# A change to a kernel

A Trainium2 kernel in raw Bass. Each change is traced through the code before it is run; then its result is given, and at the end why.

## The inputs

From the reference program:

~~~python
kernel_name = 'mk_xattn_ffn_d1_seqx_r2_6e24f9'
~~~

The reference program's inputs, by name, type and shape:

~~~text
x: float32 [16, 512, 1024]
ctx_512: float32 [16, 512, 256]
L0_xattn_Wc: float32 [1024, 1024]
L0_xattn_bc: float32 [1024]
L0_ffn_gate_kernel: float32 [1024, 32]
L0_ffn_gate_proj: float32 [32, 1024, 384]
L0_ffn_up_proj: float32 [32, 1024, 384]
L0_ffn_down_proj: float32 [32, 384, 1024]
~~~

## The kernel

This version passes the check below. Parts that the changes do not touch are left out, as marked.

~~~python
import concourse.bass as bass
from concourse import mybir
from contextlib import ExitStack
F32 = mybir.dt.float32
F32R = mybir.dt.float32r
BF16 = mybir.dt.bfloat16
I32 = mybir.dt.int32
U32 = mybir.dt.uint32
ALU = mybir.AluOpType
ACT = mybir.ActivationFunctionType
AX = mybir.AxisListType
P = 128
EPS = 1e-5
TOP_K = 8
HEAD_DIM = 64
GROUP_HEADS = 4
# ... lines 17 to 21 left out
def wait(eng, sem, value):
    if isinstance(value, int) and value <= 0:
        return
    eng.wait_ge(sem, value)
class Chain:
    def __init__(self, eng, sem, before):
        self.eng, self.sem, self.before, self.n = eng, sem, before, 0
    def then(self, instruction):
        instruction.then_inc(self.sem, 1)
        self.n += 1
        self.eng.wait_ge(self.sem, self.before + self.n)
def moe_block(nc, x, ctx_in, Wc, bc, gate_w, gate_proj, up_proj, down_proj, out):
    B, S, D = x.shape
    CD = ctx_in.shape[2]
    E, _, M = gate_proj.shape
    T = B * S
# ... lines 38 to 40 left out
    SC = S // P
    H = D // HEAD_DIM
    G = H // GROUP_HEADS
    HALF = 512
    NH = D // HALF
    TILES = T // P
# ... lines 47 to 55 left out
    assert CD == G * HEAD_DIM and TC * P == 512 and S == 512 and QUARTERS == 4
# ... lines 57 to 64 left out
    with top:
        def sb(ctx, name, shape, dt):
            return ctx.enter_context(nc.sbuf_tensor(name, shape, dt))
        def sem(name):
            return top.enter_context(nc.semaphore(name))
        banks = [top.enter_context(nc.psum_tensor(f"bank{n}", [P, 512], F32)) for n in range(8)]
# ... lines 71 to 73 left out
        attention_mem = ExitStack()
        with attention_mem:
# ... lines 76 to 80 left out
            gate_sb = sb(attention_mem, "gate_sb", [P, DC, E], F32)
            bias_row = sb(attention_mem, "bias_row", [P, D], F32)
            iota_e = sb(attention_mem, "iota_e", [P, E], F32)
            token_id = sb(attention_mem, "token_id", [P, 1], F32)
            setup_stage(nc, sb, sem, banks, Wc, bc, gate_w, xn_dram, table, out, ident, ident_r, before_bf,
                        ones_bf, gate_sb, bias_row, iota_e, token_id, slot_base, expert_base, WcT_hi, WcT_lo,
                        D=D, DC=DC, E=E, T=T, TABLE_ROWS=TABLE_ROWS)
            x_t = [sb(attention_mem, f"x_t{n}", [P, D], F32) for n in range(SC)]
            xn = sb(attention_mem, "xn", [P, D], F32)
            xq = sb(attention_mem, "xq", [P, H, 2, HEAD_DIM], F32R)
            qT = [sb(attention_mem, f"qT{n}", [P, H, P], F32R) for n in range(2)]
            ctx_sb = sb(attention_mem, "ctx_sb", [P, TC, CD], F32)
            v = sb(attention_mem, "v", [P, TC, G, 2, HEAD_DIM], F32R)
            kT = sb(attention_mem, "kT", [P, G, 512], F32R)
            kT_swapped = sb(attention_mem, "kT_swapped", [P, G, 512], F32R)
            probs = [sb(attention_mem, f"probs{n}", [P, 512], F32) for n in range(4)]
            pT_hi = [sb(attention_mem, f"pT_hi{n}", [P, TC, GROUP_HEADS, P], F32R) for n in range(2)]
# ... lines 98 to 104 stand in the diff
            x2 = sb(attention_mem, "x2", [P, D], F32)
            xn2 = sb(attention_mem, "xn2", [P, D], F32)
            xn2T = sb(attention_mem, "xn2T", [P, DC, P], F32)
            neg_max = sb(attention_mem, "neg_max", [P, H], F32)
            row_sum = sb(attention_mem, "row_sum", [P, H], F32)
            row_inv = sb(attention_mem, "row_inv", [P, BLOCK], F32)
            inv_turned = [sb(attention_mem, f"inv_turned{n}", [P, BLOCK], F32) for n in range(2)]
            bn1 = sb(attention_mem, "bn1", [P, 2, 6], F32)
            mv1 = sb(attention_mem, "mv1", [P, 2], F32)
            ln1 = sb(attention_mem, "ln1", [P, 8], F32)
            bn2 = sb(attention_mem, "bn2", [P, 2, 6], F32)
            mv2 = sb(attention_mem, "mv2", [P, 2], F32)
            ln2 = sb(attention_mem, "ln2", [P, 8], F32)
            VAR, ROOT, ERR, ROOT2, SCALE, SHIFT = range(6)
            NEWTON_STEPS = 3
            FACTOR_STEPS = 2 + 2 * NEWTON_STEPS
            ROOT_SEED = float(0x5f3759df)
# ... lines 122 to 131 left out
            chosen = sb(attention_mem, "chosen", [P, E], BF16)
            pos = sb(attention_mem, "pos", [P, E], F32)
            slot_i = sb(attention_mem, "slot_i", [P, TOP_K], I32)
            entry = sb(attention_mem, "entry", [P, TOP_K, 2], I32)
            S_BANK, PT_BANK, O_BANK, MISC = banks[0:2], banks[2:4], banks[4:6], banks[6:8]
            x_in = [sem(f"x_in{s}") for s in range(SC)]
            ctx_loaded = sem("ctx_loaded")
            x2_stored = sem("x2_stored")
            xn2_stored = sem("xn2_stored")
            table_written = sem("table_written")
            ln1_chain, stats1, pool1_chain, ln1_ready = sem("ln1_chain"), sem("stats1"), sem("pool1_chain"), sem("ln1_ready")
            xn_ready, xq_hi_ready, xq_ready, xbias_ready = sem("xn_ready"), sem("xq_hi_ready"), sem("xq_ready"), sem("xbias_ready")
            qt_done, qt_copied = sem("qt_done"), sem("qt_copied")
            vhi_ready, vlo_ready, kt_done = sem("vhi_ready"), sem("vlo_ready"), sem("kt_done")
            kt_copied, kts_copied = sem("kt_copied"), sem("kts_copied")
            scores_done, max_ready, exp_ready = sem("scores_done"), sem("max_ready"), sem("exp_ready")
            inverse_turned = sem("inverse_turned")
# ... lines 149 to 155 stand in the diff
            pool2_chain, ln2_ready, xn2_ready = sem("pool2_chain"), sem("ln2_ready"), sem("xn2_ready")
            xt2_done, xt2_copied, router_done, logits_copied = sem("xt2_done"), sem("xt2_copied"), sem("router_done"), sem("logits_copied")
            top_ready, topexp_ready, chosen_ready, rank_done = sem("top_ready"), sem("topexp_ready"), sem("chosen_ready"), sem("rank_done")
            rank_copied, entry_ready = sem("rank_copied"), sem("entry_ready")
            fence = {n: sem(f"fence_{n}") for n in ("dve", "pool", "sp")}
            BACK_STEPS = 12
            AHEAD = 3
            INVERT = {4 * g + 2: g for g in range(G)}
            OUT_SUM = {0: (1, 2), 4: (1, 3), 8: (0, 0), 12: (0, 1)}
            OUT_SPLIT = {h + 1: back_group for h, back_group in OUT_SUM.items()}
            PROJECT = {1: ((0, 0, 2),), 2: ((0, 2, 4),), 3: ((0, 4, 6),), 4: ((1, 0, 2),), 5: ((1, 2, 5),),
                       6: ((0, 6, 8),), 7: ((1, 5, 8),)}
            NEXT_STATS, NEXT_NORM, NEXT_SPLIT, NEXT_QUERIES = (1, 2), 5, 6, (9, 10, 11, 12)
            RESIDUAL, STATS2, NORM2, TRANSPOSE2, ROUTER = (7, 8), (8, 9), 12, (13, 14), 15
            CHOOSE, RANKS, PLACE = (0, 1), 3, (3, 5)
            SCATTERS = {7: (0,), 8: (1,), 9: (2,), 12: (3,), 13: (4,), 14: (5,), 15: (6, 7)}
            FIRST_TILE_VALUES, FIRST_TILE_KEYS = {0: 2, 4: 3}, {2: 2, 6: 3}
            LAST_TILE_VALUES, LAST_TILE_KEYS = {8: 0, 12: 1}, {10: 0, 14: 1}
            class Tile:
                def __init__(self, b, s):
                    self.b, self.s, self.i = b, s, b * SC + s
                    known = isinstance(b, int)
                    self.back1 = not (known and self.i < 1)
                    self.back2 = not (known and self.i < 2)
                    self.next = not (known and self.i == TILES - 1)
                    if s < SC - 1:
# ... lines 182 to 184 left out
            def all_tiles(eng, tile):
                for s in range(SC):
                    tile(Tile(0, s))
                with eng.Fori(1, B - 1) as b:
                    for s in range(SC):
                        tile(Tile(b, s))
                for s in range(SC):
                    tile(Tile(B - 1, s))
            def values_and_keys_at(t, h):
# ... lines 194 to 196 left out
                if t.s == SC - 1 and t.next:
# ... lines 198 to 201 left out
            def _(sp):
# ... lines 203 to 207 left out
                def load_ctx(b):
                    wait(sp, vlo_ready, G * b)
                    sp.dma_start(ctx_sb[:, :, :], ctx_v[:, bass.ds(b, 1), :, :].rearrange("p b c d -> p (b c) d")
                                 ).then_inc(ctx_loaded, 16)
                def load_x(i, s):
                    wait(sp, x2_ready, 2 * (i - SC) + 2)
                    sp.dma_start(x_t[s][:, :], x_rows[bass.ds(i * P, P), :]).then_inc(x_in[s], 16)
                def hold(semaphore, value):
                    sp.wait_ge(semaphore, value)
                    sp.sem_inc(fence["sp"], 1)
                def widen_inverse(i, g):
                    n = G * i + g
                    hold(inverse_turned, n + 1)
# ... lines 221 to 225 left out
                    hold(inverse_stored, 64 * n + 64)
                    wait(sp, onorm_ready, n - 1)
                    for r in range(2):
                        sp.dma_start(inv_wide[g % 2][HEAD_DIM * r:HEAD_DIM * (r + 1), :, :],
                                     inv_dram[g % 2].rearrange("(a two) q -> two a q", two=2)[r:r + 1, :, :].to_broadcast([HEAD_DIM, 2, P])
                                     ).then_inc(inverse_wide, 16)
                def tile(t):
                    if not (isinstance(t.i, int) and t.i >= TILES - 2):
                        load_x(t.i + 2, (t.s + 2) % SC)
# ... lines 235 to 238 left out
                    for g in range(G):
# ... lines 240 to 244 left out
                store(TILES - 2)
                store(TILES - 1)
                sp.wait_ge(x2_stored, 16 * TILES)
                sp.wait_ge(xn2_stored, 16 * TILES)
            @block.gpsimd
            def _(pool):
                def hold(semaphore, value):
                    if isinstance(value, int) and value <= 0:
                        return
                    pool.wait_ge(semaphore, value)
                    pool.sem_inc(fence["pool"], 1)
                def factors(f, mv, scale, chain, before, signal):
                    def column(n):
                        return f[:, n:n + 1]
                    count = before
                    def step(instruction):
# ... lines 261 to 263 left out
                        hold(chain, count)
                    step(pool.tensor_scalar(column(VAR), mv[:, 1:2], EPS, None, ALU.add))
                    step(pool.tensor_scalar(column(ROOT).bitcast(I32), column(VAR).bitcast(I32), -0.5, ROOT_SEED, ALU.mult, ALU.add))
                    at, to, grown = ROOT, ROOT2, 1.0
                    for n in range(NEWTON_STEPS):
                        step(pool.tensor_scalar(column(ERR), column(at), column(at), column(VAR), ALU.mult, ALU.mult))
                        step(pool.tensor_scalar(column(to), column(ERR), -3.0 * grown * grown, column(at), ALU.add, ALU.mult))
                        at, to, grown = to, at, -2.0 * grown ** 3
                    pool.tensor_scalar(column(SCALE), column(at), scale / grown, None, ALU.mult).then_inc(signal, 1)
                    pool.tensor_scalar(column(SHIFT), mv[:, 0:1], column(at), -scale / grown, ALU.mult, ALU.mult).then_inc(signal, 1)
                def factors1(i):
                    hold(stats1, i + 1)
                    hold(xn_ready, i)
                    factors(ln1, mv1, HEAD_DIM ** -0.5, pool1_chain, FACTOR_STEPS * i, ln1_ready)
                def queries_lo(i, s):
                    hold(xq_hi_ready, i + 1)
                    pool.tensor_tensor(xq[:, :, 1, :], xn[:, :].rearrange("p (h d) -> p h d", d=HEAD_DIM),
                                       xq[:, :, 0, :].bitcast(F32), ALU.subtract).then_inc(xq_ready, 1)
                    pool.tensor_tensor(x_t[s][:, :], x_t[s][:, :], bias_row[:, :], ALU.add).then_inc(xbias_ready, 1)
                def factors2(j):
# ... lines 284 to 291 stand in the diff
                    pool.tensor_tensor(o_norm[:, :, :], o_sum[:, :, :], inv_wide[g % 2][:, :, :], ALU.mult
                                       ).then_inc(onorm_ready, 1)
                def scatter(j, ks):
                    if ks[0] == 0:
                        hold(entry_ready, j + 1)
                    for k in ks:
                        pool.indirect_dma_start(
                            out=table, out_offset=bass.IndirectOffsetOnAxis(ap=slot_i[:, k:k + 1], axis=0),
                            in_=entry[:, k, :], in_offset=None, bounds_check=TABLE_ROWS - 1, oob_is_err=True,
                        ).then_inc(table_written, 16)
# ... lines 302 to 308 stand in the diff
                            queries_lo(t.i + 1, t.next_s)
                        if h in SCATTERS and t.back2:
                            hold(pthi_copied, H * t.i + h + 1)
                            scatter(t.i - 2, SCATTERS[h])
                        if h == 10 and t.back1:
                            factors2(t.i - 1)
                factors1(0)
# ... lines 316 to 322 stand in the diff
                pool.wait_ge(table_written, 16 * TOP_K * TILES)
            @block.scalar
            def _(act):
                def normalise1(i, s):
                    act.wait_ge(ln1_ready, 2 * i + 2)
                    wait(act, xq_ready, i)
                    act.activation(xn[:, :], x_t[s][:, :], ACT.Identity, bias=ln1[:, SHIFT:SHIFT + 1], scale=ln1[:, SCALE:SCALE + 1]
                                   ).then_inc(xn_ready, 1)
                def queries_hi(i):
                    act.wait_ge(xn_ready, i + 1)
                    wait(act, qt_done, 4 * i)
                    act.activation(xq[:, :, 0, :], xn[:, :].rearrange("p (h d) -> p h d", d=HEAD_DIM), ACT.Copy
                                   ).then_inc(xq_hi_ready, 1)
                def copy_queries(i, s, n):
                    act.wait_ge(qt_done, 4 * i + n + 1)
                    act.activation(qT[s % 2][:, 4 * n:4 * n + 4, :], MISC[n % 2][:, :].rearrange("p (h t) -> p h t", h=4),
                                   ACT.Copy).then_inc(qt_copied, 1)
                def values_hi(b, g):
                    act.wait_ge(ctx_loaded, 16 * b + 16)
                    wait(act, pv_done, G * (SC * b - 1) + g + 1)
                    act.activation(v[:, :, g, 0, :], ctx_sb[:, :, g * HEAD_DIM:(g + 1) * HEAD_DIM], ACT.Copy
                                   ).then_inc(vhi_ready, 1)
                def copy_keys(b, g):
                    act.wait_ge(kt_done, G * b + g + 1)
                    act.activation(kT[:, g, :], O_BANK[g % 2][:, :], ACT.Copy).then_inc(kt_copied, 1)
                def exponent(i, h):
                    act.wait_ge(max_ready, H * i + h + 1)
                    wait(act, pt_done, H * i + h - 3)
                    if h % GROUP_HEADS == 0:
                        wait(act, inverse_ready, G * (i - 1) + h // GROUP_HEADS + 1)
                    act.activation(probs[h % 4][:, :], S_BANK[h % 2][:, :], ACT.Exp, bias=neg_max[:, h:h + 1],
                                   accum_out=row_sum[:, h:h + 1]).then_inc(exp_ready, 1)
                def copy_probs_hi(i, h):
                    g, k = divmod(h, GROUP_HEADS)
                    act.wait_ge(pt_done, H * i + h + 1)
                    if k == 0:
# ... lines 359 to 368 stand in the diff
                        wait(act, wo_done, NH * i)
                    act.activation(oT_hi[:, 2 * g:2 * g + 2, :], o_norm[:, :, :], ACT.Copy).then_inc(othi_ready, 1)
                def normalise2(j):
                    act.wait_ge(ln2_ready, 2 * j + 2)
                    wait(act, xn2_stored, 16 * j)
                    wait(act, xt2_done, 2 * j)
                    act.activation(xn2[:, :], x2[:, :], ACT.Identity, bias=ln2[:, SHIFT:SHIFT + 1], scale=ln2[:, SCALE:SCALE + 1]
                                   ).then_inc(xn2_ready, 1)
                def copy_xn2(j, n):
                    act.wait_ge(xt2_done, 2 * j + n + 1)
                    if n == 0:
                        wait(act, router_done, j)
                    act.activation(xn2T[:, 4 * n:4 * n + 4, :], MISC[n][:, :].rearrange("p (c t) -> p c t", c=4),
                                   ACT.Copy).then_inc(xt2_copied, 1)
                def top_exponent(j):
                    act.wait_ge(top_ready, j + 1)
                    wait(act, entry_ready, j)
                    act.activation(top_e[:, :], top_v[:, :], ACT.Exp, bias=neg_top[:, :], accum_out=top_s[:, :]
                                   ).then_inc(topexp_ready, 1)
# ... lines 388 to 400 stand in the diff
                            if is_values:
                                values_hi(b, g)
                            else:
                                copy_keys(b, g)
                        if h == CHOOSE[0] and t.back2:
                            top_exponent(i - 2)
                        if h == NEXT_NORM and t.next:
                            normalise1(i + 1, t.next_s)
                        if h == NEXT_SPLIT and t.next:
                            queries_hi(i + 1)
                        if h in NEXT_QUERIES and t.next:
                            copy_queries(i + 1, t.next_s, NEXT_QUERIES.index(h))
                        if h == NORM2 and t.back1:
                            normalise2(i - 1)
                        if h in TRANSPOSE2 and t.back1:
                            copy_xn2(i - 1, TRANSPOSE2.index(h))
                values_hi(0, 0)
                values_hi(0, 1)
                normalise1(0, 0)
                queries_hi(0)
                copy_keys(0, 0)
                copy_keys(0, 1)
                for n in range(4):
                    copy_queries(0, 0, n)
                for h in range(AHEAD):
                    exponent(0, h)
# ... lines 427 to 433 stand in the diff
                    copy_xn2(TILES - 1, n)
                top_exponent(TILES - 1)
            @block.vector
            def _(dve):
                def statistics(n, sum_chain, before, bn, mv, rows, signal):
                    dve.bn_stats(bn[:, n, :], rows[:, n * HALF:(n + 1) * HALF]).then_inc(sum_chain, 1)
                    if n == 1:
                        dve.wait_ge(sum_chain, before + 2)
                        dve.sem_inc(fence["dve"], 1)
                        dve.bn_aggr(mv[:, :], bn[:, :, :]).then_inc(signal, 1)
                def statistics1(i, s, n):
                    if n == 0:
                        dve.wait_ge(x_in[s], (i - s) * (16 // SC) + 16)
                        wait(dve, ln1_ready, 2 * i)
                    statistics(n, ln1_chain, 2 * i, bn1, mv1, x_t[s], stats1)
                def values_lo(b, g):
                    dve.wait_ge(vhi_ready, G * b + g + 1)
                    dve.tensor_tensor(v[:, :, g, 1, :], ctx_sb[:, :, g * HEAD_DIM:(g + 1) * HEAD_DIM],
                                      v[:, :, g, 0, :].bitcast(F32), ALU.subtract).then_inc(vlo_ready, 1)
                def copy_keys_swapped(b, g):
                    dve.wait_ge(kt_copied, G * b + g + 1)
                    for to, at in ((0, HEAD_DIM), (HEAD_DIM, 0)):
                        dve.tensor_copy(kT_swapped[to:to + HEAD_DIM, g, :], O_BANK[g % 2][at:at + HEAD_DIM, :]
                                        ).then_inc(kts_copied, 1)
                def maximum(i, h):
                    dve.wait_ge(scores_done, H * i + h + 1)
                    dve.tensor_reduce(neg_max[:, h:h + 1], S_BANK[h % 2][:, :], AX.X, ALU.max, negate=True
                                      ).then_inc(max_ready, 1)
                def invert(i, g):
                    heads = slice(GROUP_HEADS * g, GROUP_HEADS * (g + 1))
                    dve.wait_ge(exp_ready, H * i + GROUP_HEADS * (g + 1))
                    dve.reciprocal(row_inv[:, heads], row_sum[:, heads]).then_inc(inverse_ready, 1)
                    dve.wait_ge(inverse_ready, G * i + g + 1)
                    wait(dve, inverse_stored, 64 * (G * i + g - 1))
                    dve.transpose(inv_turned[g % 2][:, :], row_inv[:, :]).then_inc(inverse_turned, 1)
                def copy_probs_lo(i, h):
                    g, k = divmod(h, GROUP_HEADS)
# ... lines 471 to 483 stand in the diff
                                      ALU.subtract).then_inc(otlo_ready, 1)
                def residual(j, n, s):
                    cols = slice(n * HALF, (n + 1) * HALF)
                    dve.wait_ge(wo_done, NH * j + n + 1)
                    if n == 0:
                        dve.wait_ge(xbias_ready, j + 1)
                        wait(dve, x2_stored, 16 * j)
                        wait(dve, xn2_ready, j)
                    dve.tensor_tensor(x2[:, cols], MISC[n][:, :], x_t[s][:, cols], ALU.add).then_inc(x2_ready, 1)
                def statistics2(j, n):
                    if n == 0:
                        wait(dve, ln2_ready, 2 * j)
                    dve.wait_ge(x2_ready, 2 * j + n + 1)
                    statistics(n, ln2_chain, 2 * j, bn2, mv2, x2, stats2)
                def copy_logits(j):
                    dve.wait_ge(router_done, j + 1)
                    dve.tensor_copy(logits[:, :], MISC[0][:, 0:E]).then_inc(logits_copied, 1)
# ... lines 501 to 509 left out
                def mark(j):
# ... lines 511 to 513 left out
                    with nc.allow_low_precision(reason="a sum of one 1 at most"):
                        dve.tensor_reduce(chosen[:, :], hot[:, :, :].rearrange("p k e -> p e k"), AX.X, ALU.add
                                          ).then_inc(chosen_ready, 1)
                    assert chain.n == 1
                def place(j):
                    chain = Chain(dve, back_chain, BACK_STEPS * j + 4)
                    dve.wait_ge(rank_done, j + 1)
                    chain.then(dve.tensor_tensor(pos[:, :], MISC[1][:, 0:E], slot_base[:, :], ALU.add))
                    chain.then(dve.tensor_tensor(slot_base[:, :], MISC[1][:, E:2 * E], slot_base[:, :], ALU.add))
# ... lines 523 to 526 left out
                    with nc.allow_low_precision(reason="one whole number below 2 ** 24 and zeros, summed in float32"):
                        chain.then(dve.tensor_reduce(slot_i[:, :], hot_pos[:, :, :], AX.X, ALU.add))
                    assert chain.n == 4
                def enter(j):
                    chain = Chain(dve, back_chain, BACK_STEPS * j + 8)
                    chain.then(dve.tensor_copy(entry[:, :, 0], token_id[:, :].to_broadcast([P, TOP_K])))
                    chain.then(dve.tensor_scalar(token_id[:, :], token_id[:, :], float(P), None, ALU.add))
                    dve.wait_ge(topexp_ready, j + 1)
                    chain.then(dve.reciprocal(top_inv[:, :], top_s[:, :]))
                    chain.then(dve.tensor_scalar(entry[:, :, 1].bitcast(F32), top_e[:, :], top_inv[:, :], None, ALU.mult))
                    dve.sem_inc(entry_ready, 1)
                    assert chain.n == 4
                def tile(t):
                    i = t.i
                    for h in range(H):
                        if h == CHOOSE[0] and t.back2:
                            copy_logits(i - 2)
                        if h + AHEAD < H:
                            maximum(i, h + AHEAD)
                        elif t.next:
                            maximum(i + 1, h + AHEAD - H)
                        if h in INVERT:
                            invert(i, INVERT[h])
                        if t.back2:
                            if h == CHOOSE[0]:
                                choose(i - 2)
# ... lines 553 to 560 stand in the diff
                            if is_values:
                                values_lo(b, g)
                            else:
                                copy_keys_swapped(b, g)
                        if t.back2:
                            if h == PLACE[0]:
                                place(i - 2)
                            if h == PLACE[1]:
                                enter(i - 2)
                        if h in NEXT_STATS and t.next:
                            statistics1(i + 1, t.next_s, NEXT_STATS.index(h))
                        if t.back1 and h in RESIDUAL:
                            residual(i - 1, RESIDUAL.index(h), (t.s - 1) % SC)
                        if t.back1 and h in STATS2:
                            statistics2(i - 1, STATS2.index(h))
                dve.memset(row_inv[:, :], 0.0)
                for n in range(2):
                    statistics1(0, 0, n)
                values_lo(0, 0)
                values_lo(0, 1)
                copy_keys_swapped(0, 0)
                copy_keys_swapped(0, 1)
                for h in range(AHEAD):
                    maximum(0, h)
                all_tiles(dve, tile)
# ... lines 586 to 592 stand in the diff
                for n in range(2):
                    statistics2(TILES - 1, n)
                for step in (copy_logits, choose, mark, place, enter):
                    step(TILES - 1)
            @block.tensor
            def _(pe):
                def transpose_queries(i, n):
                    pe.wait_ge(xq_ready, i + 1)
                    if n >= 2:
                        pe.wait_ge(qt_copied, 4 * i + n - 1)
                    elif isinstance(i, int) and i == 1:
                        pe.wait_ge(qt_copied, n + 3)
                    else:
                        wait(pe, x2_ready, 2 * (i - 2) + n + 1)
                    for k in range(4):
                        last = nc.tensor.transpose(MISC[n % 2][:, k * P:(k + 1) * P].bitcast(F32R),
                                                   xq[:, 4 * n + k, :, :].rearrange("p two d -> p (two d)"), ident_r[:, :])
# ... lines 610 to 616 stand in the diff
                    last.then_inc(kt_done, 1)
                def scores(b, s, i, h):
                    g = h // GROUP_HEADS
                    if h % 4 == 0:
                        pe.wait_ge(qt_copied, 4 * i + h // 4 + 1)
                    if h % 4 == 0 and s == 0:
                        pe.wait_ge(kt_copied, G * b + g + 1)
                        pe.wait_ge(kts_copied, 2 * (G * b + g + 1))
                    wait(pe, exp_ready, H * i + h - 1)
                    nc.tensor.matmul(S_BANK[h % 2][:, :], qT[s % 2][:, h, :], kT[:, g, :], start=True, stop=False)
                    nc.tensor.matmul(S_BANK[h % 2][:, :], qT[s % 2][:, h, :], kT_swapped[:, g, :], start=False, stop=True
                                     ).then_inc(scores_done, 1)
                def transpose_probs(i, h):
                    pe.wait_ge(exp_ready, H * i + h + 1)
                    wait(pe, ptlo_copied, H * i + h - 1)
                    for c in range(TC):
                        last = nc.tensor.transpose(PT_BANK[h % 2][:, c * P:(c + 1) * P], probs[h % 4][:, c * P:(c + 1) * P],
                                                   ident[:, :])
                    last.then_inc(pt_done, 1)
# ... lines 636 to 642 stand in the diff
                        elif s == SC - 1 and g >= 2 and not (isinstance(b, int) and b == B - 1):
                            keys = G * (b + 1) + g - 1
                        if keys is not None:
                            pe.wait_ge(kt_copied, keys)
                            pe.wait_ge(kts_copied, 2 * keys)
                    for c in cs:
                        for p in (pT_hi, pT_lo):
                            last = nc.tensor.matmul(O_BANK[g % 2][:, :], v[:, c, g, :, :].rearrange("p two d -> p (two d)"),
                                                    p[g % 2][:, c, :, :].rearrange("p h t -> p (h t)"),
                                                    start=(c == 0 and p is pT_hi), stop=(c == TC - 1 and p is pT_lo))
                    if cs[-1] == TC - 1:
                        last.then_inc(pv_done, 1)
                def project(j, n, cs):
                    if cs[0] == 0:
                        if not (isinstance(j, int) and j == TILES - 1):
                            pe.wait_ge(qt_copied, 4 * (j + 1) + 3 + n)
                        wait(pe, (logits_copied, rank_copied)[n], j)
                    for c in cs:
                        if c % 2 == 0:
                            pe.wait_ge(otlo_ready, G * j + c // 2 + 1)
# ... lines 663 to 668 left out
                def transpose_xn2(j, n):
                    pe.wait_ge(xn2_ready, j + 1)
                    if not (isinstance(j, int) and j >= TILES - 2):
# ... lines 672 to 686 left out
                def tile(t):
                    i = t.i
                    for h in range(H):
                        if h + AHEAD < H:
                            scores(t.b, t.s, i, h + AHEAD)
                        elif t.next:
# ... lines 693 to 696 left out
                        elif t.back1:
                            last_b, last_s = (t.b, t.s - 1) if t.s else (t.b - 1, SC - 1)
                            values(last_b, last_s, i - 1, G - 1, (h,))
# ... lines 700 to 704 left out
                        if t.back1:
                            for n, c0, c1 in PROJECT.get(h, ()):
                                project(i - 1, n, list(range(c0, c1)))
                        if h in NEXT_QUERIES and t.next:
                            transpose_queries(i + 1, NEXT_QUERIES.index(h))
                        if h in TRANSPOSE2 and t.back1:
                            transpose_xn2(i - 1, TRANSPOSE2.index(h))
                        if h == ROUTER and t.back1:
# ... lines 713 to 720 left out
                ranks(TILES - 2)
                values(B - 1, SC - 1, TILES - 1, G - 1, range(TC))
                for n in range(NH):
                    project(TILES - 1, n, list(range(DC)))
                for n in range(2):
                    transpose_xn2(TILES - 1, n)
                router(TILES - 1)
                ranks(TILES - 1)
        sched_row = sb(top, "sched_row", [1, SCHED * SCHED_WORDS], I32)
        tiles_over = sb(top, "tiles_over", [P, 1], I32)
        schedule_stage(nc, sb, sem, slot_base, expert_base, sched_dram, sched_row, tiles_over, T=T, E=E,
                       SCHED_COLS=SCHED_COLS, TABLE_PAD=TABLE_PAD, LEAST_TILES=LEAST_TILES)
        experts_stage(nc, sb, sem, banks, sched_row, tiles_over, xn_dram, table, gate_proj, up_proj, down_v, out,
                      T=T, D=D, DC=DC, M=M, MC=MC, E=E, TABLE_PAD=TABLE_PAD, MOST_TILES=MOST_TILES, LEAST_TILES=LEAST_TILES)
def setup_stage(nc, sb, sem, banks, Wc, bc, gate_w, xn_dram, table, out, ident, ident_r, before_bf, ones_bf, gate_sb,
# ... lines 736 to 739 left out
    with mem:
# ... lines 741 to 752 left out
        def _(sp):
# ... lines 754 to 757 left out
            sp.dma_start(table.rearrange("(p r) two -> p (r two)", p=P), empty[:, :, :].rearrange("p r two -> p (r two)")
# ... lines 759 to 782 left out
        def _(dve):
# ... lines 784 to 790 left out
            dve.tensor_scalar(empty[:, :, 0], row_m[:, :], float(T), None, ALU.add).then_inc(empty_made, 1)
# ... lines 792 to 796 left out
        def _(act):
            for k, (c, n) in enumerate(GROUPS):
                act.wait_ge(wct_done, k + 1)
                act.activation(WcT_hi[:, c, n * 512:(n + 1) * 512], banks[k % 2][:, :], ACT.Copy).then_inc(wct_hi, 1)
# ... lines 801 to 811 left out
def schedule_stage(nc, sb, sem, slot_base, expert_base, sched_dram, sched_row, tiles_over, *, T, E, SCHED_COLS, TABLE_PAD,
# ... lines 813 to 816 left out
    with mem:
# ... lines 818 to 824 left out
        part = sb(mem, "part", [P, E, E], F32)
# ... lines 826 to 872 left out
        def _(dve):
# ... lines 874 to 879 left out
            do(dve.tensor_reduce(tiles[:, :], more[:, :, :], AX.X, ALU.add))
            do(dve.tensor_tensor(part[:, :, :], upto[:, :, :], tiles[:, :].unsqueeze(1).to_broadcast([P, E, E]), ALU.mult))
            do(dve.tensor_reduce(ends[:, :], part[:, :, :], AX.X, ALU.add))
            do(dve.tensor_scalar(tiles_over[:, :], ends[:, E - 1:E], -float(LEAST_TILES), None, ALU.add))
# ... lines 884 to 886 left out
            do(dve.tensor_reduce(expert[:, :, :].rearrange("p a c -> p (a c)"), passed[:, :, :], AX.X, ALU.add))
            do(dve.tensor_tensor(taken[:, :, :], passed[:, 0:SCHED_COLS, :],
                                 tiles[:, :].unsqueeze(1).to_broadcast([P, SCHED_COLS, E]), ALU.mult))
            do(dve.tensor_reduce(first[:, :], taken[:, :, :], AX.X, ALU.add))
# ... lines 891 to 895 left out
            do(dve.tensor_reduce(halves[:, :], spared[:, :, :], AX.X, ALU.add))
            do(dve.tensor_reduce(pairs[:, :], spared[:, :, 1:LESS:2], AX.X, ALU.add))
            do(dve.tensor_tensor(whole[:, :], tiles[:, :], halves[:, :], ALU.subtract))
            do(dve.tensor_tensor(mark0[:, 0, :], whole[:, :], pairs[:, :], ALU.add))
# ... lines 900 to 906 left out
            do(dve.tensor_reduce(tile_mark[:, :, :].rearrange("p a c -> p (a c)"),
                                 own_mark[:, :, :, :].rearrange("p a c e -> p (a c) e"), AX.X, ALU.add))
# ... lines 909 to 912 left out
            do(dve.tensor_tensor(lost[:, :], over[:, 0, :], over[:, 1, :], ALU.add))
            do(dve.tensor_scalar(slots[:, :], index[:, :], float(SLOT_ROWS), None, ALU.mult))
            do(dve.scalar_tensor_tensor(out=slots2[:, :], in0=lost[:, :], scalar=-float(HALF_QUARTER), in1=slots[:, :],
                                        op0=ALU.mult, op1=ALU.add))
            do(dve.scalar_tensor_tensor(out=row0[:, :], in0=expert[:, 0, :], scalar=float(T), in1=slots2[:, :],
                                        op0=ALU.mult, op1=ALU.add))
            do(dve.tensor_scalar(row[:, :], row0[:, :], float(TABLE_PAD), None, ALU.min))
            do(dve.tensor_scalar(to_pad[:, :], row[:, :], -1.0, float(TABLE_PAD), ALU.mult, ALU.add))
            do(dve.tensor_tensor(fill[:, :, :], smaller[:, :, :], to_pad[:, :].unsqueeze(1).to_broadcast([P, 2, SCHED_COLS]),
                                 ALU.mult))
            for n, rows in ((0, LESS_TWO), (1, LESS_ONE)):
                do(dve.scalar_tensor_tensor(out=tail[:, :, n], in0=fill[:, 1 - n, :], scalar=float(rows), in1=row[:, :],
                                            op0=ALU.add, op1=ALU.add))
            do(dve.tensor_copy(sched[:, :, FIRST_ROW], row[:, :]))
            do(dve.tensor_copy(sched[:, :, TAIL_ROW:TAIL_ROW + 2], tail[:, :, :]))
            do(dve.tensor_tensor(sched[:, :, SIZE], smaller[:, 0, :], smaller[:, 1, :], ALU.add))
# ... lines 929 to 939 left out
def experts_stage(nc, sb, sem, banks, sched_row, tiles_over, xn_dram, table, gate_proj, up_proj, down_v, out, *,
# ... lines 941 to 952 left out
    with mem:
# ... lines 954 to 998 left out
        def _(sp):
            def hold(semaphore, value):
                sp.wait_ge(semaphore, value)
                sp.sem_inc(fence["sp"], 1)
            def scheduled(t, word, most):
                return sp.value_load(sched_row[0:1, bass.ds(SCHED_WORDS * t + word, 1)], min_val=0, max_val=most)
            def load_entries(t):
                first_row = scheduled(t, FIRST_ROW, TABLE_PAD)
                wait(sp, rows_made, t)
                for k in range(KQ):
                    sp.dma_start(entry_in[k * QUAD:(k + 1) * QUAD, :, :].rearrange("r (e m) two -> r e (m two)", m=2),
                                 table[bass.ds(first_row, SLOT_ROWS), :].rearrange("(e r m) two -> r e (m two)", r=QUAD, m=2)
                                 ).then_inc(entry_loaded, 16)
            def load_rows(t):
                first_row = scheduled(t, FIRST_ROW, TABLE_PAD)
                wait(sp, scattered, 16 * Q * t)
                for k in range(KQ):
                    half, m = divmod(k, 2)
                    to = entry_now[k * QUAD:(k + 1) * QUAD, :, :]
                    sp.dma_start(to[:, 0:Q - 1, :],
                                 table[bass.ds(first_row, SLOT_ROWS), :].rearrange("(q h r m) two -> h m r q two", q=Q, h=2, r=QUAD
                                                                                   )[half, m, :, 0:Q - 1, :]
                                 ).then_inc(entry_kept, 16)
                for half in range(2):
                    tail_row = scheduled(t, TAIL_ROW + half, TABLE_PAD + SLOT_ROWS - HALF_QUARTER)
                    for m in range(2):
                        k = 2 * half + m
                        sp.dma_start(entry_now[k * QUAD:(k + 1) * QUAD, Q - 1, :],
                                     table[bass.ds(tail_row, HALF_QUARTER), :].rearrange("(r m) two -> m r two", m=2)[m, :, :]
# ... lines 1028 to 1046 left out
            def tile(t):
# ... lines 1048 to 1051 left out
                hold(d_loaded, 16 * t)
# ... lines 1053 to 1064 left out
            hold(d_loaded, 16 * used)
            hold(entry_loaded, 16 * KQ * (used + 1))
            hold(entry_kept, 16 * 2 * KQ * used)
        @block.gpsimd
        def _(pool):
            def hold(semaphore, value):
                if isinstance(value, int) and value <= 0:
                    return
                pool.wait_ge(semaphore, value)
                pool.sem_inc(fence["pool"], 1)
            def gather(t):
                hold(rows_made, t + 1)
                for m in range(RUNS):
                    pair, second = divmod(m, 2)
                    if not second:
                        hold(xt_ready, PAIRS * (t - 1) + pair + 1)
                    if not (isinstance(t, int) and t < 2):
                        hold(pace, PACES * (t - 2) + GATHER_AT[m])
# ... lines 1083 to 1086 left out
            def scatter(t):
                hold(entry_kept, 16 * 2 * KQ * (t + 1))
                hold(scattered, 16 * Q * t)
                for q in range(Q):
                    hold(left_ready, Q * t + q + 1)
                    hold(right_ready, Q * t + q + 1)
                    pool.indirect_dma_start(
                        out=out, out_offset=bass.IndirectOffsetOnAxis(ap=entry_now[:, q, 0:1], axis=0),
                        in_=rows_out[:, q, :], in_offset=None, bounds_check=T + SLOT_ROWS - 1, oob_is_err=True,
                        compute_op=ALU.add).then_inc(scattered, 16)
# ... lines 1097 to 1108 left out
            for pair in range(PAIRS):
                hold(gathered[pair], 32 * used)
            hold(scattered, 16 * Q * used)
        @block.scalar
        def _(act):
            def x_hi(t, c):
                act.wait_ge(xt_ready, PAIRS * (t + 1))
                wait(act, gu_done, MC * t)
                act.activation(xT_hi[:, c, :], xT[:, c, :], ACT.Copy).then_inc(xt_hi, 1)
            def gate_up_hi(t, j):
# ... lines 1119 to 1121 left out
                act.activation(gu_hi[:, :, :, cols], gu_raw[:, :, :, cols].rearrange("p n c m -> p c n m"), ACT.Copy
                               ).then_inc(guhi_ready, 1)
            def down_hi(t, k):
                act.wait_ge(d_loaded, 16 * (t + 1))
                wait(act, down_done, OUT_GROUPS * t)
                act.activation(d_hi[:, k, :], d_raw[:, k, :], ACT.Copy).then_inc(dhi_ready, 1)
# ... lines 1128 to 1131 left out
            def left_rows(t, q):
# ... lines 1133 to 1136 left out
                act.activation(rows_out[:, q, 0:512], D_BANK[q][0][:, :], ACT.Copy,
# ... lines 1138 to 1167 left out
        def _(dve):
            def rows_to_gather(t):
# ... lines 1170 to 1174 left out
                dve.tensor_scalar(gather_row[:, :], entry_in[:, :, 0], float(KQ), quarter_no[:, :], ALU.mult, ALU.add
# ... lines 1176 to 1326 left out
def kernel(**inputs):
# ... lines 1328 to 1337 left out
    B, S, D = inputs["x"].shape
# ... lines 1339 to 1342 left out
~~~

## The check

Each version is built for the chip and then run in the instruction-level simulator with its race detector on. The run must end, and the outputs must be finite and agree with the reference within bounds. A version can fail by a data race, a semaphore race, a deadlock, NaN or inf, wrong values, a read of memory that it has not written, or a refusal by the build. The simulator fills memory that was never written with NaN and refuses most reads of bytes that still belong to an earlier tile.

## Change 1, to the kernel above

~~~diff
--- before.py
+++ after.py
@@ -98,7 +98,7 @@
             pT_lo = [sb(attention_mem, f"pT_lo{n}", [P, TC, GROUP_HEADS, P], F32R) for n in range(2)]
             oT_hi = sb(attention_mem, "oT_hi", [P, DC, P], F32R)
             oT_lo = sb(attention_mem, "oT_lo", [P, DC, P], F32R)
-            o_low = sb(attention_mem, "o_low", [HEAD_DIM, 512], F32)
+            o_halves = sb(attention_mem, "o_halves", [HEAD_DIM, 2, 512], F32)
             o_sum = sb(attention_mem, "o_sum", [P, 2, P], F32)
             o_norm = sb(attention_mem, "o_norm", [P, 2, P], F32)
             inv_wide = [sb(attention_mem, f"inv_wide{n}", [P, 2, P], F32) for n in range(2)]
@@ -149,7 +149,7 @@
             inverse_stored, inverse_wide, onorm_ready = sem("inverse_stored"), sem("inverse_wide"), sem("onorm_ready")
             inverse_ready = sem("inverse_ready")
             pt_done, pthi_copied, ptlo_copied = sem("pt_done"), sem("pthi_copied"), sem("ptlo_copied")
-            pv_done, olow_copied, osum_ready = sem("pv_done"), sem("olow_copied"), sem("osum_ready")
+            pv_done, out_copied, osum_ready = sem("pv_done"), sem("out_copied"), sem("osum_ready")
             othi_ready, otlo_ready = sem("othi_ready"), sem("otlo_ready")
             wo_done, x2_ready, back_chain, stats2 = sem("wo_done"), sem("x2_ready"), sem("back_chain"), sem("stats2")
             ln2_chain = sem("ln2_chain")
@@ -284,8 +284,15 @@
                     hold(stats2, j + 1)
                     hold(xn2_ready, j)
                     factors(ln2, mv2, 1.0, pool2_chain, FACTOR_STEPS * j, ln2_ready)
-                def normalise_out(i, g):
+                def normalise_out(i, g, earlier):
                     n = G * i + g
+                    hold(out_copied, 2 * n + 2)
+                    for before in earlier:
+                        hold(*before)
+                    for r in range(2):
+                        hi, low = (o_halves[:, part, :].rearrange("p (a two t) -> p a two t", two=2, t=P)[:, :, r, :]
+                                   for part in range(2))
+                        pool.tensor_tensor(o_sum[HEAD_DIM * r:HEAD_DIM * (r + 1), :, :], hi, low, ALU.add).then_inc(osum_ready, 1)
                     hold(osum_ready, 2 * n + 2)
                     hold(inverse_wide, 32 * n + 32)
                     hold(otlo_ready, n)
@@ -302,7 +309,9 @@
                 def tile(t):
                     for h in range(H):
                         if h in OUT_SUM and (t.back1 or not OUT_SUM[h][0]):
-                            normalise_out(t.i - OUT_SUM[h][0], OUT_SUM[h][1])
+                            normalise_out(t.i - OUT_SUM[h][0], OUT_SUM[h][1],
+                                          ((xbias_ready, t.i + 1 + (h > 6 and t.next)), (ln1_ready, 2 * (t.i + 1 + (h > 2 and t.next))),
+                                           (ln2_ready, 2 * (t.i - 1 + (h > 10)) if t.back1 else 0)))
                         if h == 2 and t.next:
                             factors1(t.i + 1)
                         if h == 6 and t.next:
@@ -316,7 +325,7 @@
                 queries_lo(0, 0)
                 all_tiles(pool, tile)
                 for g in (G - 2, G - 1):
-                    normalise_out(TILES - 1, g)
+                    normalise_out(TILES - 1, g, ())
                 scatter(TILES - 2, range(TOP_K))
                 factors2(TILES - 1)
                 scatter(TILES - 1, range(TOP_K))
@@ -359,10 +368,12 @@
                         wait(act, pv_done, G * i + g - 1)
                     act.activation(pT_hi[g % 2][:, :, k, :], PT_BANK[h % 2][:, :].rearrange("p (c t) -> p c t", c=TC),
                                    ACT.Copy).then_inc(pthi_copied, 1)
-                def copy_out_low(i, g):
+                def copy_out(i, g):
                     act.wait_ge(pv_done, G * i + g + 1)
                     wait(act, osum_ready, 2 * (G * i + g))
-                    act.activation(o_low[:, :], O_BANK[g % 2][HEAD_DIM:P, :], ACT.Copy).then_inc(olow_copied, 1)
+                    for part in range(2):
+                        act.activation(o_halves[:, part, :], O_BANK[g % 2][HEAD_DIM * part:HEAD_DIM * (part + 1), :], ACT.Copy
+                                       ).then_inc(out_copied, 1)
                 def split_out_hi(i, g):
                     act.wait_ge(onorm_ready, G * i + g + 1)
                     if g == 0:
@@ -388,13 +399,13 @@
                 def tile(t):
                     i = t.i
                     for h in range(H):
+                        if h in OUT_SUM and (t.back1 or not OUT_SUM[h][0]):
+                            copy_out(i - OUT_SUM[h][0], OUT_SUM[h][1])
                         copy_probs_hi(i, h)
                         if h + AHEAD < H:
                             exponent(i, h + AHEAD)
                         elif t.next:
                             exponent(i + 1, h + AHEAD - H)
-                        if h in OUT_SUM and (t.back1 or not OUT_SUM[h][0]):
-                            copy_out_low(i - OUT_SUM[h][0], OUT_SUM[h][1])
                         if h in OUT_SPLIT and (t.back1 or not OUT_SPLIT[h][0]):
                             split_out_hi(i - OUT_SPLIT[h][0], OUT_SPLIT[h][1])
                         for b, g, is_values in values_and_keys_at(t, h):
@@ -427,7 +438,7 @@
                 all_tiles(act, tile)
                 top_exponent(TILES - 2)
                 for g in (G - 2, G - 1):
-                    copy_out_low(TILES - 1, g)
+                    copy_out(TILES - 1, g)
                     split_out_hi(TILES - 1, g)
                 normalise2(TILES - 1)
                 for n in range(2):
@@ -471,13 +482,6 @@
                     dve.wait_ge(pthi_copied, H * i + h + 1)
                     dve.tensor_tensor(pT_lo[g % 2][:, :, k, :], PT_BANK[h % 2][:, :].rearrange("p (c t) -> p c t", c=TC),
                                       pT_hi[g % 2][:, :, k, :].bitcast(F32), ALU.subtract).then_inc(ptlo_copied, 1)
-                def sum_out(i, g):
-                    dve.wait_ge(olow_copied, G * i + g + 1)
-                    wait(dve, onorm_ready, G * i + g)
-                    for r in range(2):
-                        hi, low = (o.rearrange("p (a two t) -> p a two t", two=2, t=P)[:, :, r, :]
-                                   for o in (O_BANK[g % 2][0:HEAD_DIM, :], o_low[:, :]))
-                        dve.tensor_tensor(o_sum[HEAD_DIM * r:HEAD_DIM * (r + 1), :, :], hi, low, ALU.add).then_inc(osum_ready, 1)
                 def split_out_lo(i, g):
                     dve.wait_ge(othi_ready, G * i + g + 1)
                     dve.tensor_tensor(oT_lo[:, 2 * g:2 * g + 2, :], o_norm[:, :, :], oT_hi[:, 2 * g:2 * g + 2, :].bitcast(F32),
@@ -553,8 +557,6 @@
                             if h == CHOOSE[1]:
                                 mark(i - 2)
                         copy_probs_lo(i, h)
-                        if h in OUT_SUM and (t.back1 or not OUT_SUM[h][0]):
-                            sum_out(i - OUT_SUM[h][0], OUT_SUM[h][1])
                         if h in OUT_SPLIT and (t.back1 or not OUT_SPLIT[h][0]):
                             split_out_lo(i - OUT_SPLIT[h][0], OUT_SPLIT[h][1])
                         for b, g, is_values in values_and_keys_at(t, h):
@@ -586,7 +588,6 @@
                 for step in (copy_logits, choose, mark, place, enter):
                     step(TILES - 2)
                 for g in (G - 2, G - 1):
-                    sum_out(TILES - 1, g)
                     split_out_lo(TILES - 1, g)
                 for n in range(2):
                     residual(TILES - 1, n, SC - 1)
@@ -610,7 +611,7 @@
                     last.then_inc(qt_done, 1)
                 def transpose_keys(b, g):
                     pe.wait_ge(vlo_ready, G * b + g + 1)
-                    wait(pe, osum_ready, 2 * (G * (SC * b - 1) + g + 1))
+                    wait(pe, out_copied, 2 * (G * (SC * b - 1) + g + 1))
                     for c in range(TC):
                         last = nc.tensor.transpose(O_BANK[g % 2][:, c * P:(c + 1) * P].bitcast(F32R),
                                                    v[:, c, g, :, :].rearrange("p two d -> p (two d)"), ident_r[:, :])
@@ -636,7 +637,7 @@
                 def values(b, s, i, g, cs):
                     if cs[0] == 0:
                         pe.wait_ge(ptlo_copied, H * i + GROUP_HEADS * (g + 1))
-                        wait(pe, osum_ready, 2 * (G * i + g - 1))
+                        wait(pe, out_copied, 2 * (G * i + g - 1))
                         keys = None
                         if s == 0 and g < 2:
                             keys = G * b + g + 3
~~~

### Trace

1. Hunks in order.
   - `o_low [64,512]` becomes `o_halves [64,2,512]`, 2048 bytes more per partition.
   - `olow_copied` becomes `out_copied`.
   - `normalise_out` on Pool gains a wait, the `earlier` waits and two adds into `o_sum`. Its in-loop call passes three waits, its tail call `()`.
   - `copy_out_low` becomes `copy_out`: two ACT copies out of `O_BANK[g % 2]`. In `tile` it moves ahead of `copy_probs_hi`; the ACT tail is renamed.
   - `sum_out` and its in-loop and tail calls leave the Vector queue.
   - `transpose_keys` and `values` on PE wait on `out_copied`, not `osum_ready`.

2. Space. Some small tiles are hidden, and so are the `WcT_hi` and `WcT_lo` declarations. The total cannot be formed. Growth is 2 KiB, and the printed lines show no overflow.

3. Operands. `activation(o_halves[:, part, :], O_BANK[g % 2][64*part:64*(part+1), :])` has shape [64,512] on both sides, an fp32 PSUM read on ScalarE and an SBUF write. The partition move 64 to 0 occurred in the old copy, and part 0 has no move.
   The Pool add takes two [64,2,128] views, both SBUF from partition 0, and writes `o_sum[64r:64r+64]`. The view of 512 as (2,2,128) with `r` fixed fits. No PSUM operand reaches GpSimd, which the Trainium skill's PSUM page forbids.
   For r=1 the input starts at 0 and the output at 64. Does a rule refuse that on Pool? The GPSIMD page says each core works on its native 16 partitions for `tensor_tensor`, without saying whether an output may start elsewhere. This remains a residual risk, not a shown fault.

4. Pool ordering. The Trainium skill's GPSIMD page warns that a Pool instruction reading partitions another core wrote needs a semaphore wait. Both adds read ACT data after `hold(out_copied, 2 * n + 2)`, and the multiply follows `hold(osum_ready, 2 * n + 2)`, which needs both adds complete. For n=0 the values are 2 and 2; for n=5 they are 12 and 12. Adds r=0 and r=1 write disjoint partitions and both read `o_halves` from partition 0, so no wait between them is needed.

5. Old `sum_out` had `wait(dve, onorm_ready, G * i + g)`, protecting `o_sum` from overwrite before the previous multiply had read it. The new code has no such line on Pool. Does add n race with multiply n-1?
   `OUT_SUM` puts sums at h=0,4,8,12 and `OUT_SPLIT` puts splits at h=1,5,9,13. ACT thus queues copy_out(n-1), split_out_hi(n-1), copy_out(n). The split runs `act.wait_ge(onorm_ready, G * i + g + 1)`, i.e. n for group n-1. Hence `out_copied` 2n+2 cannot arrive before `onorm_ready` n.
   First trip n=0 has no predecessor. Middle: i=2, h=0 is n=6; split n=5 ran at h=13 of tile 1 and waited for 6. Tail: copy_out(2), split(2), copy_out(3), split(3). The split's wait closes this.

6. `o_halves` reuse. `wait(act, osum_ready, 2 * (G * i + g))` at n waits for 2n, so both adds of n-1 have read both halves before copy n starts. Each half is written before the first read, since `out_copied` reaches 2 only after both n=0 copies. `o_norm` keeps `hold(otlo_ready, n)` and the ACT split wait as before.

7. The `earlier` waits: could Pool wait on increments it has not yet issued?
   - `xbias_ready`: 1 before the loop, one more at h=6. At tile 0, h=8 the value is 0+1+1=2, after `queries_lo(1)`. At h=4 of tile 1 it is 2, already issued. On the last tile `t.next` is false and the value is TILES, already issued.
   - `ln1_ready`: 2 before the loop, 2 more at h=2. Tile 1, h=0 asks 4, issued in tile 0; h=4 asks 6, issued at h=2.
   - `ln2_ready`: `factors2(i-1)` at h=10. Tile 1, h=8 asks 0 and is skipped; h=12 asks 2, issued at h=10. Tile 5, h=0 asks 8, from factors2(3) at tile 4.
   All are earlier Pool increments, so none can block for ever. At the tail `()` suffices: h=12 of the last tile already waited for ln2_ready 2·(TILES-1), and the later multiply is covered by step 5.

8. PSUM reuse by PE. `values` for n waits `out_copied` 2(n-1), meaning both copies of group n-2, the previous occupant of `O_BANK[g % 2]`. For n=2 that is 2; for n=9 it is 16. `transpose_keys(b=1, g=0)` waits 2·(4·3+1)=26, that is n=12, last tile group 0. DVE no longer reads attention outputs from these banks, so ACT's completion covers every remaining output reader.
   DVE still reads keys there in `copy_keys_swapped`. Was the old DVE-sourced wait hiding an order? `values` waits `kts_copied` explicitly with `keys`, before it overwrites the bank, so the key reads remain ordered.

9. Removed DVE waits. Do other DVE writes lean on them?
   - `split_out_lo` waits `othi_ready`, which follows ACT's `onorm_ready` and, for g=0, `wo_done`.
   - `invert` waits `exp_ready` and `inverse_stored`.
   - `residual` waits `wo_done`, `xbias_ready`, `x2_stored` and `xn2_ready`.
   - `values_lo` follows `vhi_ready`, itself behind `pv_done`.
   - `copy_probs_lo` waits `pthi_copied`; the ACT copy waits `pv_done` at k=0.
   None needs the removed lines.

10. Deadlock through the ACT move. copy_out at h=8 now precedes `copy_probs_hi(8)` and `exponent(11)`. The PE chunk schedule is partly omitted, but `values(last_b, last_s, i - 1, G - 1, (h,))` gives one chunk per head. Group 3 then ends at PE h=3 for the sum at h=4, if that branch covers the first four heads.
    At PE h=3, scores(6) needs `exp_ready` through head 4, issued at ACT h=1; transpose_probs needs low copies already under way. `project` at h=3 uses c=4,5 and needs group 2's `otlo_ready`, whose split is at h=1. At PE h=11 query part 2 needs `qt_copied` from ACT h=9. Router at h=15 needs xn2 copies of ACT h=14. None needs ACT at or after the waiting copy.

11. Does Pool supplying `osum_ready` close a new cycle? Before adding n, Pool needs only ACT copy n and its own past work. ACT copy n needs adds n-1, and ACT already waited for multiply n-1 in its split. `inverse_wide` is waited after the adds as before, so SP gains no dependency. The last group needs count 2·G·TILES, which the two tail calls complete.

12. Semaphores: only ACT increments `out_copied`, only Pool now increments `osum_ready`, and each wait asks for an even total after both pieces. No competing increment meets them.

13. Forecast: the version passes. The riskiest new access is Pool's write to `o_sum` without its own `onorm_ready` wait, closed by ACT's split wait ahead of the next copy_out. Residual risks are the Pool partition move and the hidden space total; no printed line turns either into a fault.

Verdict before the run: it passes the check (chance of passing: 82 in 100).

### Result

The version passed the check. It also gave the right result on a Trainium2 chip.

## Why change 1 passed

A near version failed with a data race:

~~~text
RaceCondition: Serialization hazard (Pool instruction with Q7 core 4 writing SBUF partitions 64-79 then Pool instruction with Q7 core 0 writing SBUF partitions 64-79): the earlier instruction is Pool instruction #40 and engine Pool is only synchronized with Pool instructions through #38 when the current instruction issues; two Q7 cores both reading, or both writing, the same 16 SBUF partitions at the same time can corrupt data and hang the Pool engine (seen on trn2 hardware). Make the Pool engine wait for the earlier instruction's completion before it issues the current one.
Earlier instruction:
[cut]
~~~

From that version to this one:

~~~diff
--- before.py
+++ after.py
@@ -285,7 +285,9 @@
                     hold(xn2_ready, j)
                     factors(ln2, mv2, 1.0, pool2_chain, FACTOR_STEPS * j, ln2_ready)
-                def normalise_out(i, g):
+                def normalise_out(i, g, earlier):
                     n = G * i + g
                     hold(out_copied, 2 * n + 2)
+                    for before in earlier:
+                        hold(*before)
                     for r in range(2):
                         hi, low = (o_halves[:, part, :].rearrange("p (a two t) -> p a two t", two=2, t=P)[:, :, r, :]
@@ -308,5 +310,7 @@
                     for h in range(H):
                         if h in OUT_SUM and (t.back1 or not OUT_SUM[h][0]):
-                            normalise_out(t.i - OUT_SUM[h][0], OUT_SUM[h][1])
+                            normalise_out(t.i - OUT_SUM[h][0], OUT_SUM[h][1],
+                                          ((xbias_ready, t.i + 1 + (h > 6 and t.next)), (ln1_ready, 2 * (t.i + 1 + (h > 2 and t.next))),
+                                           (ln2_ready, 2 * (t.i - 1 + (h > 10)) if t.back1 else 0)))
                         if h == 2 and t.next:
                             factors1(t.i + 1)
@@ -322,5 +326,5 @@
                 all_tiles(pool, tile)
                 for g in (G - 2, G - 1):
-                    normalise_out(TILES - 1, g)
+                    normalise_out(TILES - 1, g, ())
                 scatter(TILES - 2, range(TOP_K))
                 factors2(TILES - 1)
~~~

The easiest place to break was the r=1 add, which writes `o_sum[HEAD_DIM * r:HEAD_DIM * (r + 1), :, :]` on partitions 64-127. Cores are counted from the operand's start, so core 0 writes 64-79 there. A full-width Pool instruction writes 64-79 with core 4. The message supplies the rule: two Q7 cores both writing, or both reading, the same 16 partitions at once can corrupt data and hang the engine.

Several full-width instructions carry no hold straight after them: the `SCALE` and `SHIFT` writes in `factors`, and the two operations in `queries_lo`. Without the `earlier` loop Pool waited only on `out_copied`, and the near version reported #40 unsynchronised beyond #38. The printed part names no operands; #40 is likely the bias add, the last Pool compute before the first sum.

`for before in earlier: hold(*before)` closes this with `xbias_ready`, `ln1_ready` and `ln2_ready`. Their values are what Pool has already issued: at tile 0, h=8 they are 2, 4 and 0.

The previous full-width multiply is covered by `act.wait_ge(onorm_ready, G * i + g + 1)` ahead of the next copy. The multiply after the adds has `hold(osum_ready, 2 * n + 2)`. The tail may pass `()`, because h=12 of the last tile already waited for all that Pool had issued on the three semaphores, and `factors2(TILES - 1)` comes after the tail sums.

The trace in hindsight. Steps 5 and 7 come closest: the multiply order and the reachability of the `earlier` values, both recounted correctly. The trace did not reach the main risk, since step 7 asks only whether the waits can block and not what they protect. Step 13 is false in "The riskiest new access is Pool's write to `o_sum` without its own `onorm_ready` wait": the near version failed on cores 4 and 0 both writing partitions 64-79, and the `earlier` holds fix that. Step 3 touched the partition move but left it as a doubt; step 4 covered reads of another core's output and the two adds against each other, but not the earlier full-width Pool writes. The pass settles the build's acceptance of the move and the space doubt of step 2. Step 10 rested partly on left-out PE lines.

To carry over: when work moves to Pool with an operand starting at a partition other than 0, map cores from that start and check that Pool waits for, or drains, every earlier Pool instruction in which another core wrote the same 16 partitions that the new one writes, or read the same 16 that it reads.
